# A change to a kernel

A Trainium2 kernel in raw Bass. Each change is traced through the code before it is run; then its result is given, and at the end why.

## The inputs

From the reference program:

~~~python
kernel_name = 'mk_gps_d2_gnn_r8_1495c2'
~~~

The reference program's inputs, by name, type and shape:

~~~text
x: float32 [6250, 256]
src: int32 [200000]
dst: int32 [200000]
edge_type_8: int32 [200000]
node_type_4: int32 [6250]
L0_gnn_k_linears: float32 [4, 256, 256]
L0_gnn_q_linears: float32 [4, 256, 256]
L0_gnn_v_linears: float32 [4, 256, 256]
L0_gnn_a_linears: float32 [4, 256, 256]
L0_gnn_relation_att: float32 [8, 4, 64, 64]
L0_gnn_relation_msg: float32 [8, 4, 64, 64]
L0_gnn_relation_pri: float32 [8, 4]
L0_gnn_skip: float32 [4]
L0_mix_Wqkv: float32 [1536, 256]
L0_mix_Wout: float32 [256, 512]
L0_mix_bout: float32 [256]
L0_ffn_attention_mask: float32 [8, 1, 1, 512]
L0_ffn_wr: float32 [256, 1]
L0_ffn_br: float32 [1]
L0_ffn_w1: float32 [256, 1024]
L0_ffn_b1: float32 [1024]
L0_ffn_w2: float32 [1024, 256]
L0_ffn_b2: float32 [256]
L1_gnn_W1: float32 [256, 64]
L1_gnn_b1: float32 [64]
L1_gnn_g1: float32 [64]
L1_gnn_be1: float32 [64]
L1_gnn_W2: float32 [64, 2]
L1_gnn_b2: float32 [2]
L1_gnn_g2: float32 [2]
L1_gnn_be2: float32 [2]
L1_gnn_Wd: float32 [2, 256]
L1_gnn_bd: float32 [256]
L1_mix_w_norm1: float32 [256]
L1_mix_w_qkv: float32 [256, 768]
L1_mix_w_out: float32 [256, 256]
L1_mix_b_out: float32 [256]
L1_mix_w_norm2: float32 [256]
L1_ffn_Wr: float32 [256, 8]
L1_ffn_br: float32 [8]
L1_ffn_W1: float32 [8, 256, 256]
L1_ffn_b1: float32 [8, 256]
L1_ffn_g1: float32 [8, 256]
L1_ffn_be1: float32 [8, 256]
L1_ffn_m1: float32 [8, 256]
L1_ffn_v1: float32 [8, 256]
L1_ffn_W2: float32 [8, 256, 256]
L1_ffn_b2: float32 [8, 256]
L1_ffn_g2: float32 [8, 256]
L1_ffn_be2: float32 [8, 256]
L1_ffn_m2: float32 [8, 256]
L1_ffn_v2: float32 [8, 256]
L1_ffn_Wo: float32 [8, 256, 256]
L1_ffn_bo: float32 [8, 256]
~~~

## The kernel

This version passes the check below. Parts that the changes do not touch are left out, as marked.

~~~python
from contextlib import ExitStack
import numpy as np
import concourse.bass as bass
# ... lines 4 to 9 stand in the diff
AX = mybir.AxisListType
P = 128
N = 6250
D = 256
E = 200000
NT = 50
NP = NT * P
NB = 50
BW = 126
RB = 13
T = RB * P
G = 8
GROUPS = 208
FULL = E // P
REST = E - FULL * P
NEG = -1.0e30
R, H, DK = 8, 4, 64
C_CNT, C_LAST, C_M, C_EX, C_V = 0, 1, 2, 6, 10
CW = C_V + D
NS = 52
# ... lines 30 to 36 left out
        self.eng, self.sem, self.n, self.base = eng, sem, 0, 0
    def done(self, ins):
        ins.then_inc(self.sem, 1)
        self.n += 1
        return ins
    def settle(self):
        self.eng.wait_ge(self.sem, self.base + self.n)
    def link(self, ins):
        self.done(ins)
        self.settle()
    def enter(self, i, per):
        self.outer, self.per = self.n, per
# ... lines 49 to 54 left out
def wait_after(eng, sems, i, s, back=0, per=1, less=0):
    j = s - back
    count = (i + j // len(sems) + 1) * per - less
    if not (isinstance(count, int) and count <= 0):
        eng.wait_ge(sems[j % len(sems)], count)
def wait_count(eng, sem, count):
    if not (isinstance(count, int) and count <= 0):
        eng.wait_ge(sem, count)
def in_turns(eng, groups, slots, parts, peeled=1):
# ... lines 64 to 77 left out
def index_tables(nc, sem, bank, c, dram, src, dst, etype, ntype):
    with ExitStack() as ctx:
        def sbt(name, shape, dt=F32):
            return ctx.enter_context(nc.sbuf_tensor(name, shape, dt))
        raw = sbt("raw_edges", [P, 4, RB, P], I32)
# ... lines 83 to 93 left out
        first = sbt("first_step", [P, NB])
        shift = sbt("tile_less_step", [P, NB])
        delta = sbt("delta", [P, 2, NB - 1])
        chosen = sbt("chosen", [P, RB, NB - 1])
# ... lines 98 to 100 left out
        slot_i = sbt("carry_slot_i", [P, 1], I32)
        tile_f = sbt("tile_f", [P, RB])
        tile_i = sbt("tile_i", [P, RB], I32)
        blk = sbt("blk", [P, RB])
        blk_i = sbt("blk_i", [P, RB], I32)
        st = sbt("step_rows", [P, RB, 5, P])
        rel = sbt("rel", [P, RB, P])
        inb = sbt("inb", [P, RB, P])
        rels = sbt("rels", [P, RB, P])
        mask = sbt("mask_s", [P, RB, P + 1])
        key = sbt("key", [P, RB])
# ... lines 112 to 117 stand in the diff
        tiles_i, tiles, first_tile = sbt("tiles_i", [P, 4], I32), sbt("tiles", [P, 4]), sbt("first_tile", [P, 4])
        base, fifty = sbt("base", [P, 4]), sbt("fifty", [P, 1])
        node, at = sbt("node_no", [P, NT]), sbt("at", [P, NT])
        at_i, at_of = sbt("at_i", [P, 3, NT], I32), sbt("at_of", [P, 2, NT])
        kind_f, kind_i = sbt("kind_f", [1, NS]), sbt("kind_i", [1, NS], I32)
        valid, order_f, order_i = sbt("valid", [P, NS]), sbt("order_f", [P, 2, NS]), sbt("order_i", [P, 2, NS], I32)
        place_hot = st[:].rearrange("p b c j -> p (b c j)")[:, 0:NT * P].rearrange("p (t n) -> p t n", n=P)
        tile_hot = cols[:].rearrange("p k c g -> p (k c g)")[:, 0:NT * NS].rearrange("p (t n) -> p t n", n=NS)
        types_cleared, types_in, tri_made, types_counted, types_spread, placed, sorted_, order_ready = (
            sem(x) for x in ("types_cleared", "types_in", "tri_made", "types_counted", "types_spread", "nodes_placed",
                             "nodes_sorted", "order_ready"))
        loaded, filled, dve, tabled, counted, spread = (sem(x) for x in (
# ... lines 130 to 136 stand in the diff
        def _(sp):
            sp.wait_ge(types_cleared, 1)
            sp.dma_start(types_i[0:N // NT, :], ntype.rearrange("(p t) -> p t", t=NT)).then_inc(types_in, 16)
            sp.wait_ge(filled, 3)
            for n, (a, off) in enumerate(((dst, 0), (dst, 1), (src, 0), (etype, 0))):
                sp.dma_start(raw[:, n, 0:12, :], a[off:off + 12 * P * P].rearrange("(b p j) -> p b j", p=P, j=P)).then_inc(loaded, 16)
                rows = FULL - 12 * P
                sp.dma_start(raw[0:rows, n, 12, :],
                             a[off + 12 * P * P:off + FULL * P].rearrange("(p j) -> p j", j=P)).then_inc(loaded, 16)
                sp.dma_start(raw[rows:rows + 1, n, 12, 0:REST - off],
                             a[FULL * P + off:E].rearrange("(a j) -> a j", a=1)).then_inc(loaded, 16)
            last = dst[0:FULL * P].rearrange("(t j) -> t j", j=P)[:, P - 1:P]
            sp.dma_start(prev_i[1:P, 0:1], last[0:P - 1, :], allow_slow_non_contiguous=True).then_inc(loaded, 16)
            for b in range(1, RB):
                rows = min(P, FULL - (b * P - 1))
                sp.dma_start(prev_i[0:rows, b:b + 1], last[b * P - 1:b * P - 1 + rows, :],
                             allow_slow_non_contiguous=True).then_inc(loaded, 16)
            sp.wait_ge(written, 1)
            sp.dma_start(dram["tile_rows"].rearrange("(b p) n -> p b n", p=P),
                         tab[:].rearrange("p b c j -> p b (c j)")).then_inc(tabled, 16)
# ... lines 157 to 165 left out
            sp.dma_start(dram["keys"].rearrange("(b p) -> p b", p=P), key[:], allow_slow_non_contiguous=True).then_inc(stored, 16)
            sp.dma_start(dram["blocks"].rearrange("(b p) -> p b", p=P), blk_i[:], allow_slow_non_contiguous=True).then_inc(stored, 16)
            sp.wait_ge(copied, RB)
            sp.dma_start(dram["cols"].rearrange("p k c g -> p (k c g)"),
# ... lines 170 to 176 stand in the diff
            v.memset(types_i[:], 9).then_inc(types_cleared, 1)
            v.memset(raw[:, 0:2, :, :], N).then_inc(filled, 1)
            v.memset(raw[:, 2:4, :, :], 0).then_inc(filled, 1)
            v.memset(prev_i[:], -1).then_inc(filled, 1)
            v.wait_ge(types_in, 16)
            v.wait_ge(c["ready"], c["n"])
            ch.done(v.tensor_scalar(fifty[:], c["pcol"][:], float(NT), 1.0, ALU.mult, ALU.add))
            ch.link(v.tensor_copy(types[:], types_i[:]))
            ch.done(v.tensor_scalar(node[:], c["iota"][:, 0:NT], fifty[:], None, ALU.add))
# ... lines 186 to 190 left out
                ch.done(v.tensor_tensor_scan(rank[:, n, :], is_type[:, n, :], c["zero"][:, 0:NT], 0.0, ALU.add, ALU.add))
# ... lines 192 to 197 left out
            ch.link(v.tensor_tensor_scan(first_tile[:], tiles[:], c["zero"][:, 0:4], 0.0, ALU.add, ALU.add))
            ch.link(v.tensor_tensor(first_tile[:], first_tile[:], tiles[:], ALU.subtract))
            ch.done(v.tensor_scalar(kind_f[:], c["iota"][0:1, 0:NS], first_tile[0:1, 1:2], None, ALU.is_ge))
            ch.link(v.scalar_tensor_tensor(base[:], first_tile[:], float(P), bank[4][:, 0:4], ALU.mult, ALU.add))
            ch.done(v.scalar_tensor_tensor(kind_f[:], c["iota"][0:1, 0:NS], first_tile[0:1, 2:3], kind_f[:], ALU.is_ge, ALU.add))
            ch.link(v.tensor_tensor(rank[:], rank[:], base[:].unsqueeze(2).broadcast_to([P, 4, NT]), ALU.add))
            ch.done(v.scalar_tensor_tensor(kind_f[:], c["iota"][0:1, 0:NS], first_tile[0:1, 3:4], kind_f[:], ALU.is_ge, ALU.add))
# ... lines 205 to 212 left out
            ch.done(v.tensor_tensor(tile_hot, c["iota"][:, 0:NS].unsqueeze(1).broadcast_to([P, NT, NS]),
                                    at_of[:, 1, :].unsqueeze(2).broadcast_to([P, NT, NS]), ALU.is_equal))
            ch.done(v.tensor_tensor(place_hot, c["iota"][:].unsqueeze(1).broadcast_to([P, NT, P]),
                                    at_of[:, 0, :].unsqueeze(2).broadcast_to([P, NT, P]), ALU.is_equal))
            ch.settle()
            v.tensor_tensor(tile_hot, tile_hot, node[:].unsqueeze(2).broadcast_to([P, NT, NS]), ALU.mult).then_inc(placed, 1)
# ... lines 219 to 230 left out
            ch.done(v.tensor_scalar(edge_of[:], c["iota"][:, 0:NB - 1].unsqueeze(1).broadcast_to([P, RB, NB - 1]),
                                    float(BW), float(BW), ALU.mult, ALU.add))
# ... lines 233 to 248 left out
            ch.link(v.tensor_tensor_scan(first[:], wide[:], c["zero"][:, 0:NB], 0.0, ALU.add, ALU.add))
# ... lines 250 to 272 left out
            v.tensor_copy(tile_i[:], tile_f[:]).then_inc(ready, 1)
            ch.done(v.tensor_copy(slot_i[:], c["pcol"][:]))
# ... lines 275 to 298 left out
            ch.link(v.scalar_tensor_tensor(key[:], st[:, :, 0, 0], 1.0, cin[:], ALU.add, ALU.mult))
            v.tensor_scalar(key[:], key[:], -1.0, None, ALU.add).then_inc(inblock, 1)
            for b in range(RB):
                v.wait_ge(turned, b + 1)
                k0, k1 = b * P // G, (b + 1) * P // G
                for x in range(5):
                    o = (ends if x % 2 else cols)[:, k0:k1, x // 2, :]
                    if x < 2:
                        o = o.bitcast(I32)
                    ch.done(v.tensor_copy(o, bank[2 * (b % 2) + x // 4][:, (x % 4) * P:(x % 4 + 1) * P]
# ... lines 309 to 314 stand in the diff
            g.affine_select(out=tri[:], in_=c["ones"][:], compare_op=ALU.is_gt, fill=0.0, base=0, pattern=[[1, P]],
                            channel_multiplier=-1).then_inc(tri_made, 1)
            g.wait_ge(ready, 1)
            g.wait_ge(sorted_, 1)
            g.wait_ge(tabled, 16)
            for b in range(RB):
                g.indirect_dma_start(out=st[:, b, :, :].rearrange("p c j -> p (c j)"), out_offset=None,
                                     in_=dram["tile_rows"],
                                     in_offset=bass.IndirectOffsetOnAxis(ap=tile_i[:, b:b + 1].bitcast(U32), axis=0)
                                     ).then_inc(gathered, 16)
        @block.tensor
        def _(t):
            t.wait_ge(c["ready"], c["n"])
# ... lines 328 to 330 left out
            t.matmul(bank[4][:, 4:8], c["ones"][:], of_type[:], start=True, stop=True).then_inc(types_spread, 1)
            t.wait_ge(placed, 1)
# ... lines 333 to 336 left out
            t.matmul(bank[0][:, 0:NB], c["ones"][:], later[:], start=True, stop=True).then_inc(spread, 1)
            t.wait_ge(gathered, 16 * RB)
            t.wait_ge(inblock, 1)
            for b in range(RB):
# ... lines 341 to 344 left out
                ins.then_inc(turned, 1)
def constants(nc, sb, sem):
    ident = sb("ident", [P, P])
    iota_i = sb("iota_i", [P, P], I32)
    iota = sb("iota", [P, P])
    pcol_i = sb("pcol_i", [P, 1], I32)
    pcol = sb("pcol", [P, 1])
    tile_no_i = sb("tile_no_i", [P, RB], I32)
    tile_no = sb("tile_no", [P, RB])
    ones = sb("ones", [P, P])
    zero = sb("zero", [P, 512])
    made, ready = sem("iotas_made"), sem("constants_ready")
    with nc.Block() as block:
        @block.gpsimd
        def _(g):
            g.memset(ident[:], 0.0).then_inc(made, 1)
            g.iota(iota_i[:], pattern=[[1, P]], base=0, channel_multiplier=0).then_inc(made, 1)
            g.iota(pcol_i[:], pattern=[[0, 1]], base=0, channel_multiplier=1).then_inc(made, 1)
            g.iota(tile_no_i[:], pattern=[[P, RB]], base=0, channel_multiplier=1).then_inc(made, 1)
            g.wait_ge(made, 4)
            g.affine_select(out=ident[:], in_=ident[:], compare_op=ALU.not_equal, fill=1.0, base=0,
                            pattern=[[-1, P]], channel_multiplier=1).then_inc(ready, 1)
        @block.vector
        def _(v):
            v.wait_ge(made, 4)
            v.tensor_copy(iota[:], iota_i[:]).then_inc(ready, 1)
            v.tensor_copy(pcol[:], pcol_i[:]).then_inc(ready, 1)
            v.tensor_copy(tile_no[:], tile_no_i[:]).then_inc(ready, 1)
            v.memset(ones[:], 1.0).then_inc(ready, 1)
            v.memset(zero[:], 0.0).then_inc(ready, 1)
    return dict(ident=ident, iota=iota, pcol=pcol, tile_no=tile_no, ones=ones, zero=zero, ready=ready, n=6)
LT = 5
def layernorm_turned(nc, sem, name, bank, c, x_dram, xt, xn_dram=None):
    with ExitStack() as ctx:
        def sbt(nm, shape, dt=F32):
            return ctx.enter_context(nc.sbuf_tensor(f"{name}_{nm}", shape, dt))
        def pair(nm):
            return [sem(f"{name}_{nm}{s}") for s in range(2)]
        groups = NT // LT
# ... lines 384 to 390 left out
        x_in, stats_made, var_ready, sd_ready, rs_ready, xn_ready, turned, taken, stored = (
# ... lines 392 to 394 left out
        block = ctx.enter_context(nc.Block())
        rows = x_dram.rearrange("(g t p) d -> g p t d", p=P, t=LT)
        @block.sync
        def _(sp):
            with sp.Fori(0, groups // 2) as i:
                for s in range(2):
                    sp.wait_ge(xn_ready[s], i * LT)
                    sp.dma_start(x[:, s], rows[bass.ds(i * 2 + s, 1)].rearrange("g p t d -> (g p) t d")
                                 ).then_inc(x_in[s], 16)
# ... lines 404 to 447 left out
        def _(a):
            a.wait_ge(eps_ready, 1)
            with a.Fori(0, groups // 2) as i:
                for s in range(2):
                    a.wait_ge(var_ready[s], i * LT + LT)
                    a.wait_ge(rs_ready[s], i)
                    a.activation(sd[:, s, :], mv[:, s, :, 1], ACT.Sqrt, bias=eps[:]).then_inc(sd_ready[s], 1)
# ... lines 455 to 470 left out
        def sbt(nm, shape, dt=F32):
            return ctx.enter_context(nc.sbuf_tensor(f"nt_{nm}", shape, dt))
        def sems(*names):
            return (sem(f"nt_{n}") for n in names)
# ... lines 475 to 499 left out
        order_in, w_in, wm_in, zeroed, w_turned, w_made, wm_turned, wo_turned, wm_ready = sems(
            "order_in", "w_in", "wm_in", "zeroed", "w_turned", "w_made", "wm_turned", "wo_turned", "wm_ready")
        eps_ready, stats_made, var_ready, sd_ready, inverted, rs_ready, xn_ready, x_turned, xt_taken = sems(
            "eps_ready", "stats_made", "var_ready", "sd_ready", "inverted", "rs_ready", "xn_ready", "x_turned", "xt_taken")
        picked, q_made, q_taken, kv_made, kv_taken, table_made, low_taken, high_taken = sems(
            "picked", "q_made", "q_taken", "kv_made", "kv_taken", "table_made", "low_taken", "high_taken")
        projected, halves_taken, squared, ss_ready, sdm_ready, paired, roots, normed, summed = sems(
            "projected", "halves_taken", "squared", "ss_ready", "sdm_ready", "paired", "roots", "normed", "summed")
# ... lines 508 to 512 left out
        q_stored, stored = ([sem(f"nt_{n}{s}") for s in range(2)] for n in ("q_stored", "stored"))
        LOADS = 6 + 1 + 8
        block = ctx.enter_context(nc.Block())
# ... lines 516 to 691 left out
            v.tensor_copy(rsm[:, 0, 0:2], c["ones"][:, 0:2]).then_inc(dots_ready, 1)
            v.wait_ge(m2_made, 1)
            ch.link(v.tensor_copy(m2[:], psum[:, 0:4, 0:D]))
            v.tensor_copy(rsm[:, 1, 0:2], c["ones"][:, 0:2]).then_inc(m2_ready, 1)
# ... lines 696 to 826 left out
SLOTS = 4
# ... lines 828 to 840 left out
    CHUNK = 16
    with ExitStack() as ctx:
        def sbt(nm, shape, dt=F32):
            return ctx.enter_context(nc.sbuf_tensor(f"ae_{nm}", shape, dt))
        def slots(nm):
            return [sem(f"ae_{nm}{s}") for s in range(SLOTS)]
# ... lines 847 to 860 left out
        blocks = step_sums[0:1].rearrange("p m n -> p (m n)")[:, 0:T // 2].bitcast(I32)
        packed_f = step_sums[0:1].rearrange("p m n -> p (m n)")[:, T // 2:T // 2 + T // G]
        packed = sbt("packed", [1, T // G], I32)
        less_p = sbt("less_partition", [P, 1])
        q_in, blocks_in, cleared, place_ready = (sem(f"ae_{n}") for n in ("q_in", "blocks_in", "cleared", "place_ready"))
        pack_chain, packed_ready = sem("ae_pack_chain"), sem("ae_packed_ready")
        rows_in, loaded, gathered, node_hot, expanded, scored, turned = (
            slots(n) for n in ("rows_in", "loaded", "gathered", "node_hot", "expanded", "scored", "turned"))
        maxed, back, exps, weighted, edge_hot, marked = (
            slots(n) for n in ("maxed", "back", "exps", "weighted", "edge_hot", "marked"))
# ... lines 871 to 876 left out
        block = ctx.enter_context(nc.Block())
# ... lines 878 to 888 left out
            def rows(i):
                for s in range(SLOTS):
                    k = i * SLOTS + s
                    wait_count(sp, expanded[s], i)
                    sp.dma_start(oht[:, s, :], dram["rel_rows"][bass.ds(k * G, G)].rearrange("g n -> (g n)")
                                 .unsqueeze(0).broadcast_to([P, G * P])).then_inc(rows_in[s], 16)
                    wait_count(sp, weighted[s], i * 2)
                    sp.dma_start(mk[:, s, :], dram["mask"][bass.ds(k * G, G)].rearrange("g h n -> (g h) n")
                                 ).then_inc(loaded[s], 16)
# ... lines 898 to 988 left out
            v.tensor_scalar(less_p[:], c["pcol"][:], -1.0, None, ALU.mult).then_inc(place_ready, 1)
# ... lines 990 to 1063 left out
            def look_up(i, s):
                at[:] = [t.snap(x) for x in blocks_of(t, packed, i * SLOTS + s)]
# ... lines 1066 to 1105 left out
        def sbt(nm, shape, dt=F32):
            return ctx.enter_context(nc.sbuf_tensor(f"mc_{nm}", shape, dt))
        row = sbt("row", [P, CW])
# ... lines 1109 to 1115 left out
        dab, ab, add = sbt("dab", [P, 2, H]), sbt("ab", [P, 2, H]), sbt("add", [P, CW])
        zrow = sbt("zrow", [NP - NB * BW, CW])
        (rows_in, keys_in, zeroed, zstored, dve, indexed, node_in, merged, scattered, tri_made) = (
            sem(f"mc_{n}") for n in ("rows_in", "keys_in", "zeroed", "zstored", "dve", "indexed", "node_in", "merged",
                                     "scattered", "tri_made"))
        m_ready, m_turned, mt_ready, m_spread, dw_ready, w_ready, scaled, added, dab_ready, ab_ready = (
            sem(f"mc_{n}") for n in ("m_ready", "m_turned", "mt_ready", "m_spread", "dw_ready", "w_ready", "scaled",
                                     "added", "dab_ready", "ab_ready"))
        gate = sem("mc_gate")
        block = ctx.enter_context(nc.Block())
# ... lines 1126 to 1211 left out
        def _(a):
            with a.Fori(0, RB) as b:
                a.wait_ge(dw_ready, b + 1)
                a.activation(w[:], dw[:], ACT.Exp).then_inc(w_ready, 1)
                a.wait_ge(dab_ready, b * 2 + 2)
                a.activation(ab[:], dab[:], ACT.Exp).then_inc(ab_ready, 1)
# ... lines 1218 to 1231 left out
        def sbt(nm, shape, dt=F32):
            return ctx.enter_context(nc.sbuf_tensor(f"aa_{nm}", shape, dt))
        def sems(*names):
            return (sem(f"aa_{n}") for n in names)
        S = 8
# ... lines 1237 to 1241 left out
        rows = sbt("rows", [P, S, CW])
# ... lines 1243 to 1249 left out
        order_in, w_in, sg_ready, wa_ready, agg_ready, turned, aggt_ready, made, out_ready, zeroed = sems(
            "order_in", "w_in", "sg_ready", "wa_ready", "agg_ready", "turned", "aggt_ready", "made", "out_ready", "zeroed")
        bounded, inverted, biased, cnt_in, sd_ready, dinv_ready = sems(
            "bounded", "inverted", "biased", "cnt_in", "sd_ready", "dinv_ready")
        rows_in, xr_in, xs_in, stored = ([sem(f"aa_{n}{s}") for s in range(S)] for n in ("rows_in", "xr_in", "xs_in", "stored"))
        block = ctx.enter_context(nc.Block())
# ... lines 1256 to 1295 left out
        def _(a):
            a.wait_ge(w_in, 64)
            a.activation(sg[:], skip[:], ACT.Sigmoid).then_inc(sg_ready, 1)
            for j in range(NS):
                a.wait_ge(turned, j + 1)
                wait_count(a, made, j - S + 1)
                a.activation(aggt[:, j % S].rearrange("p c n -> p (c n)"), bank[j % 4][:, 0:D], ACT.Copy).then_inc(aggt_ready, 1)
            a.wait_ge(cnt_in, 16)
            a.activation(dinv[:], cnt[:], ACT.Sqrt, bias=c["ones"][:, 0:1]).then_inc(sd_ready, 1)
# ... lines 1305 to 1375 left out
    PER = 6
    with ExitStack() as ctx:
        def sbt(nm, shape, dt=F32):
            return ctx.enter_context(nc.sbuf_tensor(f"rf_{nm}", shape, dt))
        def sems(*names):
            return (sem(f"rf_{n}") for n in names)
# ... lines 1382 to 1550 left out
            def evict(k):
                v.wait_ge(y_made, k + 1)
                v.tensor_tensor(y[:, k, :], bank[4 + k % 2][:, 0:D], b2[:], ALU.add).then_inc(y_taken, 1)
# ... lines 1554 to 1584 left out
HID = 64
# ... lines 1586 to 1596 left out
        def sbt(nm, shape, dt=F32):
            return ctx.enter_context(nc.sbuf_tensor(f"lp_{nm}", shape, dt))
# ... lines 1599 to 1620 left out
        def _(sp):
            sp.dma_start(wf[:], w1.rearrange("(c p) n -> p c n", p=P)).then_inc(w_in, 16)
            def load(i, s):
                wait_after(sp, xn_ready, i, s, 2, per=LT)
                sp.dma_start(x[:, s], rows[i * 2 + s]).then_inc(x_in[s], 16)
            spelled_out(groups, 2, ((0, load),))
# ... lines 1627 to 1729 left out
        def sbt(nm, shape, dt=F32):
            return ctx.enter_context(nc.sbuf_tensor(f"g1_{nm}", shape, dt))
        def sems(*names):
            return (sem(f"g1_{n}") for n in names)
        def slots(nm):
            return [sem(f"g1_{nm}{s}") for s in range(S)]
# ... lines 1736 to 2035 left out
        def sbt(nm, shape, dt=F32):
            return ctx.enter_context(nc.sbuf_tensor(f"{name}_{nm}", shape, dt))
        def sems(*names):
            return (sem(f"{name}_{n}") for n in names)
# ... lines 2040 to 2050 left out
        def _(sp):
            if not on_chip:
                sp.dma_start(h[:], sums_in.rearrange("(t p) n -> p t n", p=P)).then_inc(w_in, 16)
                sp.dma_start(o[:], own.rearrange("(t p) n -> p t n", p=P)).then_inc(w_in, 16)
            for n, x in enumerate(w):
                sp.dma_start(vec[:, n, :], x.unsqueeze(0).broadcast_to([P, W])).then_inc(w_in, 16)
            if w_next is not None:
                sp.dma_start(wnx[:].rearrange("p a b -> p (a b)"),
                             w_next.rearrange("a b -> (a b)").unsqueeze(0).broadcast_to([P, W * 2])).then_inc(w_in, 16)
        @block.gpsimd
        def _(g):
            g.iota(node[:], pattern=[[P, NT]], base=0, channel_multiplier=1).then_inc(iota_made, 1)
        @block.tensor
        def _(t):
            for n in range(2):
                t.wait_ge(part_ready, n + 1)
                t.matmul(bank[0][:, 0:W], c["ones"][:], part[:], start=True, stop=True).then_inc(mean_made, 1)
        @block.scalar
        def _(a):
            a.wait_ge(var_ready, 1)
            a.activation(sd[:], part[:], ACT.Sqrt, bias=eps[:]).then_inc(sd_ready, 1)
# ... lines 2072 to 2110 left out
def layernorm_with_graph(nc, sem, name, bank, c, r_dram, zn, w_graph, xt, x_out):
    with ExitStack() as ctx:
        def sbt(nm, shape, dt=F32):
            return ctx.enter_context(nc.sbuf_tensor(f"{name}_{nm}", shape, dt))
# ... lines 2115 to 2133 left out
        def _(sp):
            for n in range(2):
                sp.dma_start(vec[:, n, :], w_graph[n].unsqueeze(0).broadcast_to([P, D])).then_inc(w_in, 16)
            def load(i, s):
                k = i * 2 + s
                wait_after(sp, xn_ready, i, s, 3, per=LT)
                wait_count(sp, stored[k % 3], k // 3 * 16)
                sp.dma_start(x[:, k % 3], rows[k]).then_inc(x_in[k % 3], 16)
            spelled_out(groups, 2, ((0, load),))
        @block.gpsimd
        def _(g):
            def store(i, s):
                k = i * 2 + s
                g.wait_ge(added[k % 3], (k // 3 + 1) * 2 * LT)
                g.dma_start(out[k], x[:, k % 3]).then_inc(stored[k % 3], 16)
            spelled_out(groups, 2, ((0, store),))
            for s in range(3):
                g.wait_ge(stored[s], (groups - s + 2) // 3 * 16)
        @block.vector
        def _(v):
# ... lines 2154 to 2172 left out
            def normalise(i, s):
# ... lines 2174 to 2177 left out
                wait_after(v, turned, i, s, 2)
                for n in range(LT):
                    v.tensor_scalar(xn[:, s, n, :], x[:, k % 3, n, :], mv[:, s, n, 0:1], rs[:, s, n:n + 1],
                                    ALU.subtract, ALU.mult).then_inc(xn_ready[s], 1)
# ... lines 2182 to 2185 left out
        def _(a):
            a.wait_ge(eps_ready, 1)
            def root(i, s):
                wait_after(a, var_ready, i, s, per=LT)
                wait_after(a, rs_ready, i, s, 2)
                a.activation(sd[:, s, :], mv[:, s, :, 1], ACT.Sqrt, bias=eps[:]).then_inc(sd_ready[s], 1)
            def take(i, s):
                wait_after(a, turned, i, s)
                first = (i * 2 + s) * LT * P
                for cc in range(2):
                    for n in range(3):
                        w = min(2, LT - 2 * n)
                        a.activation(xt[:, cc, first + 2 * n * P:first + (2 * n + w) * P].rearrange("p (t n) -> p t n", n=P),
                                     bank[3 * s + n][:, 0:w * D].rearrange("p (t c n) -> p t c n", c=2, n=P)[:, :, cc, :],
                                     ACT.Copy).then_inc(taken[s], 1)
            spelled_out(groups, 2, ((0, root), (-2, take)))
        @block.tensor
        def _(t):
            def turn(i, s):
                wait_after(t, taken, i, s, 2, per=6)
                for n in range(LT):
                    wait_after(t, xn_ready, i, s, per=LT, less=LT - 1 - n)
                    for cc in range(2):
                        ins = t.transpose(bank[3 * s + n // 2][:, (n % 2) * D + cc * P:(n % 2) * D + (cc + 1) * P],
                                          xn[:, s, n, cc * P:(cc + 1) * P], c["ident"][:])
                ins.then_inc(turned[s], 1)
# ... lines 2212 to 2349 stand in the diff
    with ExitStack() as ctx:
        def sbt(nm, shape, dt=F32):
            return ctx.enter_context(nc.sbuf_tensor(f"em_{nm}", shape, dt))
        def sems(*names):
            return (sem(f"em_{n}") for n in names)
# ... lines 2355 to 2365 left out
        w_in, bn_in, dve, eps_ready, root_ready, fac_ready, fac_turned, affine_ready = sems(
            "w_in", "bn_in", "dve", "eps_ready", "root_ready", "fac_ready", "fac_turned", "affine_ready")
        logits_made, logits_biased, logits_turned, logits_taken, centred, exped, x_in_sem, started = sems(
            "logits_made", "logits_biased", "logits_turned", "logits_taken", "centred", "exped", "x_in", "started")
        h1_made, h1_taken, h2_made, h2_taken, y_made, y_added, stored = sems(
# ... lines 2371 to 2373 left out
        rows = x_in.rearrange("(t p) d -> p t d", p=P)
        ROW_LAST = N - (NT - 2) * P
        @block.sync
        def _(sp):
# ... lines 2378 to 2381 left out
            sp.dma_start(br[:], w["br"].unsqueeze(1), allow_slow_non_contiguous=True).then_inc(w_in, 16)
# ... lines 2383 to 2387 left out
            with sp.Fori(0, NI) as i:
                sp.wait_ge(started, i * 2)
                sp.dma_start(x[:], rows[:, bass.ds(i * 2, 2), :]).then_inc(x_in_sem, 16)
        @block.gpsimd
        def _(g):
            with g.Fori(0, NI - 1) as i:
                g.wait_ge(y_added, i * 2 * NE + 2 * NE)
                g.dma_start(out[bass.ds(i * 2 * P, 2 * P), :].rearrange("(t p) d -> p t d", p=P), o[:]).then_inc(stored, 16)
            g.wait_ge(y_added, NI * 2 * NE)
            g.dma_start(out[(NT - 2) * P:N, :], o[0:ROW_LAST, 0, :]).then_inc(stored, 16)
            g.wait_ge(stored, 16 * NI)
# ... lines 2399 to 2448 left out
        def _(a):
# ... lines 2450 to 2460 left out
            with a.Fori(0, NI) as i:
                for e in range(NE + 1):
                    for layer, f, made, taken, read, b, h in ((0, e, h1_made, h1_taken, h2_made, 0, h1),
# ... lines 2464 to 2468 left out
                        for cc in range(2):
                            k = 2 * f + cc
                            ins = a.activation(h[:, f % 2, cc, :], bank[b + f % 2][:, cc * 2 * P:(cc + 1) * 2 * P], ACT.Relu,
                                               bias=affine[:, layer, 1, k:k + 1], scale=affine[:, layer, 0, k:k + 1])
# ... lines 2473 to 2522 left out
def stage(build, nc, *args):
    taken = []
    def sem(name):
        taken.append(nc.alloc_semaphore(name=name))
        return taken[-1]
# ... lines 2528 to 2531 left out
def graph_network(nc, args, out):
    def scratch(name, shape, dt=F32):
        return nc.dram_tensor(name, shape, dt).ap()
# ... lines 2535 to 2538 left out
    dram = dict(
        tile_rows=scratch("tile_rows", (T, 5 * P)), rel_rows=scratch("rel_rows", (T, P)),
        mask=scratch("run_ends", (T, H, P + 1)), keys=scratch("carry_keys", (T,)), blocks=scratch("step_blocks", (T,), I32),
        cols=scratch("edge_columns", (P, T // G, 3, G)), ends=scratch("edge_ends", (P, T // G, 2, G)), table=scratch("edge_table", (R * N, 2 * D)),
# ... lines 2543 to 2549 stand in the diff
    with ExitStack() as ctx:
        def sb(name, shape, dt=F32):
            return ctx.enter_context(nc.sbuf_tensor(name, shape, dt))
        psum = ctx.enter_context(nc.psum_tensor("psum", [P, 8, 512], F32))
# ... lines 2554 to 2557 left out
        zt, zs, zn = (sb(n, [P, NT, 2]) for n in ("zt", "zs", "zn"))
# ... lines 2559 to 2595 left out
~~~

## The check

Each version is built for the chip and then run in the instruction-level simulator with its race detector on. The run must end, and the outputs must be finite and agree with the reference within bounds. A version can fail by a data race, a semaphore race, a deadlock, NaN or inf, wrong values, a read of memory that it has not written, or a refusal by the build. The simulator fills memory that was never written with NaN and refuses most reads of bytes that still belong to an earlier tile. The race detector takes semaphore waits and drains, with what follows from them, as order. Queue order serves between TensorE's matmuls and transposes, except in the row-tile case below; on another engine it does not order a compute instruction's write after an earlier compute instruction's read, whatever the distance. It also counts as data races, when nothing orders them, two engines on one PSUM bank and 32-partition quadrant, reads included; two matmuls from different row tiles of one tiling mode into one bank and quadrant; and two Pool instructions in which different Q7 cores both read or both write the same 16 partitions, the cores being counted from each operand's start partition. A wait on an engine's compute instruction covers its earlier compute instructions. Most reads of SBUF or PSUM bytes last written under another tensor's name are refused, padding included.

## Change 1, to the kernel above

~~~diff
--- before.py
+++ after.py
@@ -4,6 +4,7 @@
 from concourse import mybir
 F32 = mybir.dt.float32
 I32 = mybir.dt.int32
+BF16 = mybir.dt.bfloat16
 U32 = mybir.dt.uint32
 ALU = mybir.AluOpType
 ACT = mybir.ActivationFunctionType
@@ -112,6 +113,7 @@
         cin = sbt("cin", [P, RB])
         cols = sbt("cols_s", [P, T // G, 3, G], F32)
         ends = sbt("ends_s", [P, T // G, 2, G], F32)
+        low = sbt("low", [P, RB, P], BF16)
         types_i, types = sbt("types_i", [P, NT], I32), sbt("types_f", [P, NT])
         is_type, rank = sbt("is_type", [P, 4, NT]), sbt("rank", [P, 4, NT])
         of_type, tri = sbt("of_type", [P, 4]), sbt("earlier", [P, P])
@@ -130,7 +132,7 @@
             "edges_loaded", "edges_filled", "index_chain", "tile_rows_written", "tiles_counted", "tile_counts_spread"))
         ready, gathered, turned, copied, stored = (sem(x) for x in (
             "step_tiles_ready", "step_rows_gathered", "columns_turned", "columns_copied", "tables_stored"))
-        written = sem("tile_rows_ready")
+        written, low_ready = sem("tile_rows_ready"), sem("low_ready")
         inblock = sem("block_columns_ready")
         block = ctx.enter_context(nc.Block())
         @block.sync
@@ -170,7 +172,9 @@
                          cols[:].rearrange("p k c g -> p (k c g)")).then_inc(stored, 16)
             sp.dma_start(dram["ends"].rearrange("p k c g -> p (k c g)"),
                          ends[:].rearrange("p k c g -> p (k c g)")).then_inc(stored, 16)
-            sp.wait_ge(stored, 16 * (8 + RB))
+            sp.wait_ge(low_ready, 1)
+            sp.dma_start(dram["low"].rearrange("(b p) j -> p b j", p=P), low[:]).then_inc(stored, 16)
+            sp.wait_ge(stored, 16 * (9 + RB))
         @block.vector
         def _(v):
             ch = Chain(v, dve)
@@ -309,6 +313,9 @@
                                           .rearrange("p (k g) -> p k g", g=G)))
                 ch.settle()
                 v.tensor_copy(tile_f[:, 0:1], slot[:]).then_inc(copied, 1)
+            ch.link(v.tensor_copy(raw[:, 0], st[:, :, 1, :]))
+            ch.link(v.tensor_scalar(raw[:, 1], raw[:, 0], P - 1, None, ALU.bitwise_and))
+            v.tensor_copy(low[:], raw[:, 1]).then_inc(low_ready, 1)
         @block.gpsimd
         def _(g):
             g.wait_ge(c["ready"], c["n"])
@@ -2212,138 +2219,199 @@
             spelled_out(groups, 2, ((0, turn),))
 def gcn_edges_narrow(nc, sem, psum, bank, c, dram, zt, sums):
     W = 2
-    S = 2
-    groups = -(-(FULL + 1) // (G * S)) * S
+    S = 4
+    ROWS = 8
+    PER = 4
+    COLS = W * NT
+    CHUNK = PER * PER
+    CT = 32
     with ExitStack() as ctx:
         def sbt(nm, shape, dt=F32):
             return ctx.enter_context(nc.sbuf_tensor(f"gn_{nm}", shape, dt))
-        def slots(nm):
-            return [sem(f"gn_{nm}{s}") for s in range(S)]
-        ends = sbt("ends", [P, RB, 2, P])
-        ends_i = sbt("ends_i", [P, RB, 2, P], I32)
-        part_i = sbt("part_i", [P, RB, 2, P], I32)
-        tiles, places = sbt("tiles", [P, RB, 2, P]), sbt("places", [P, RB, 2, P])
-        cols = sbt("cols", [P, 3, T])
-        row = sbt("row", [P, S, G * P])
-        tile_hot = sbt("tile_hot", [P, S, 2, G, NT])
+        def sems(*names):
+            return (sem(f"gn_{n}") for n in names)
+        ends = sbt("ends", [P, GROUPS, 2, G])
+        tile_i, tile = sbt("tile_i", [P, GROUPS, G], I32), sbt("tile", [P, GROUPS, G])
+        zc, rest = sbt("zc", [P, W, NT]), sbt("rest", [P, 2, W, NT])
+        z3 = sbt("z3", [P, 3, W, NT], BF16)
+        row = sbt("row", [P, ROWS, G * P], BF16)
+        hot = sbt("hot", [P, S, G * P], BF16)
+        picked = sbt("picked", [P, S, G, W, NT])
+        pair = sbt("pair", [P, S, G, CT])
         place = sbt("place", [P, S, G, P])
-        picked = sbt("picked", [P, G, NT, W])
-        pair = sbt("pair", [P, G, W])
-        spread = sbt("spread", [P, S, G, NT, W])
-        less_p = sbt("less_partition", [P, 1])
-        ends_in, chain, split, turned, kept, low_stored, less_ready, ready, summed = (
-            sem(f"gn_{n}") for n in ("ends_in", "chain", "split", "turned", "kept", "low_stored", "less_ready", "ready",
-                                     "summed"))
-        row_in, row_hot, tiles_far, tiles_hot, place_hot, looked_up, chosen, paired, spread_made, added = (
-            slots(n) for n in ("row_in", "row_hot", "tiles_far", "tiles_hot", "place_hot", "looked_up", "chosen", "paired",
-                               "spread_made", "added"))
+        out = sbt("out", [P, 2, PER * P])
+        turned = sbt("turned", [P, RB, P])
+        blk_i, blk = sbt("blk_i", [P, RB], I32), sbt("blk", [P, RB])
+        odd_i, odd = sbt("odd_i", [P, 1], I32), sbt("odd", [P, 1])
+        block_hot, of_channel = sbt("block_hot", [P, RB, NB]), sbt("of_channel", [P, RB, W, NB])
+        res, tiles = sbt("res", [W * NB, P]), sbt("tiles", [NT, W, P])
+        ends_in, blocks_in, chain, cleared, tiles_ready, z_ready, channels_ready = sems(
+            "ends_in", "blocks_in", "chain", "cleared", "tiles_ready", "z_ready", "channels_ready")
+        row_hot, looked_up, picks_made, paired, far, placed, scattered, evicted = sems(
+            "row_hot", "looked_up", "picks_made", "paired", "far", "placed", "scattered", "evicted")
+        joined, res_ready, zeroed, res_stored, tiles_in, tiles_turned = sems(
+            "joined", "res_ready", "zeroed", "res_stored", "tiles_in", "tiles_turned")
+        row_in = [sem(f"gn_row_in{s}") for s in range(ROWS)]
+        kept = [sem(f"gn_kept{s}") for s in range(2)]
+        back = [sem(f"gn_back{s}") for s in range(2)]
         block = ctx.enter_context(nc.Block())
+        EVICTIONS = GROUPS // PER
         @block.sync
         def _(sp):
-            sp.dma_start(ends[:].rearrange("p b c j -> p b (c j)"),
-                         dram["tile_rows"].rearrange("(b p) n -> p b n", p=P)[:, :, 0:2 * P]).then_inc(ends_in, 16)
-            sp.wait_ge(split, 1)
-            sp.dma_start(dram["low"].rearrange("(b p) j -> p b j", p=P), places[:, :, 1, :]).then_inc(low_stored, 16)
-            sp.wait_ge(low_stored, 16)
-            with sp.Fori(0, groups // S) as i:
-                for s in range(S):
-                    sp.wait_ge(looked_up[s], i)
-                    sp.dma_start(row[:, s, :], dram["low"][bass.ds((i * S + s) * G, G)].rearrange("g n -> (g n)")
-                                 .unsqueeze(0).broadcast_to([P, G * P])).then_inc(row_in[s], 16)
+            def rows(k):
+                wait_count(sp, row_hot, k - ROWS + 1)
+                sp.dma_start(row[:, k % ROWS, :], dram["low"][k * G:(k + 1) * G, :].rearrange("g n -> (g n)").unsqueeze(0)
+                             .broadcast_to([P, G * P])).then_inc(row_in[k % ROWS], 16)
+            def keep(m):
+                sp.wait_ge(evicted, m + 1)
+                for n in range(PER):
+                    sp.dma_start(dram["pair_sums"].rearrange("(m k q c) n -> m q c k n", k=PER, q=PER, c=W)[m, n],
+                                 out[CT * n:CT * n + W, m % 2].rearrange("c (k n) -> c k n", k=PER)).then_inc(kept[m % 2], 16)
+            def bring_back(x):
+                for n in range(2):
+                    sp.wait_ge(kept[n], (x + 1) * PER // 2 * PER * 16)
+                sp.dma_start(turned[:, x, :], dram["pair_sums"][x * P:(x + 1) * P, :]).then_inc(back[x % 2], 16)
+            sp.dma_start(ends[:].rearrange("p k c g -> p (k c g)"), dram["ends"].rearrange("p k c g -> p (k c g)")).then_inc(ends_in, 16)
+            for k in range(ROWS):
+                rows(k)
+            sp.dma_start(blk_i[:], dram["blocks"].rearrange("(x p) -> p x", p=P), allow_slow_non_contiguous=True
+                         ).then_inc(blocks_in, 16)
+            sp.dma_start(dram["narrow"][:, NB * BW:NP], c["zero"][0:W, 0:NP - NB * BW]).then_inc(zeroed, 16)
+            for k in range(GROUPS):
+                if k + ROWS < GROUPS:
+                    rows(k + ROWS)
+                if k % PER == PER - 1 and k >= 2 * PER:
+                    keep(k // PER - 2)
+                if k % CHUNK == CHUNK - 1 and k >= 2 * CHUNK:
+                    bring_back(k // CHUNK - 2)
+            keep(EVICTIONS - 2)
+            keep(EVICTIONS - 1)
+            bring_back(RB - 2)
+            bring_back(RB - 1)
+            sp.wait_ge(res_ready, 1)
+            for n in range(W):
+                sp.dma_start(dram["narrow"][n, 0:NB * BW].rearrange("(b p) -> b p", p=BW), res[n * NB:(n + 1) * NB, 0:BW]
+                             ).then_inc(res_stored, 16)
+            sp.wait_ge(zeroed, 16)
+            sp.wait_ge(res_stored, 32)
+            sp.dma_start(tiles[:], dram["narrow"].rearrange("c (t p) -> t c p", p=P)).then_inc(tiles_in, 16)
         @block.scalar
         def _(a):
-            a.wait_ge(less_ready, 1)
-            def hot(i, s):
-                wait_after(a, row_in, i, s, per=16)
-                a.activation(row[:, s, :], row[:, s, :], ACT.Square, bias=less_p[:]).then_inc(row_hot[s], 1)
-                wait_after(a, row_hot, i, s, per=2, less=1)
-                a.activation(row[:, s, :], row[:, s, :], ACT.Relu, bias=c["ones"][:, 0:1], scale=-1.0
-                             ).then_inc(row_hot[s], 1)
-                both = tile_hot[:, s].rearrange("p x n t -> p (x n t)")
-                wait_after(a, tiles_far, i, s, per=2)
-                a.activation(both, both, ACT.Square).then_inc(tiles_hot[s], 1)
-                wait_after(a, tiles_hot, i, s, per=2, less=1)
-                a.activation(both, both, ACT.Relu, bias=c["ones"][:, 0:1], scale=-1.0).then_inc(tiles_hot[s], 1)
-            in_turns(a, groups, S, ((0, hot),))
-        @block.gpsimd
-        def _(g):
-            g.wait_ge(ready, 1)
-            def distance(i, s):
-                wait_after(g, spread_made, i, s, S)
-                first = (i * S + s) * G
-                for x in range(2):
-                    g.tensor_tensor(tile_hot[:, s, x], c["iota"][:, 0:NT].unsqueeze(1).broadcast_to([P, G, NT]),
-                                    cols[:, x, bass.ds(first, G)].unsqueeze(2).broadcast_to([P, G, NT]), ALU.subtract
-                                    ).then_inc(tiles_far[s], 1)
-            in_turns(g, groups, S, ((0, distance),))
-        @block.tensor
-        def _(t):
-            t.wait_ge(split, 1)
-            for b in range(RB):
-                if b >= 2:
-                    t.wait_ge(kept, b - 1)
-                for x, a in enumerate((tiles[:, b, 0, :], tiles[:, b, 1, :], places[:, b, 0, :])):
-                    ins = t.transpose(bank[b % 2][:, x * P:(x + 1) * P], a, c["ident"][:])
-                ins.then_inc(turned, 1)
-            t.wait_ge(kept, RB)
-            t.matmul(bank[6], c["zero"][:, 0:P], c["zero"][:], start=True, stop=False, skip_group_check=True)
-            def look_up(i, s):
-                wait_after(t, row_hot, i, s, per=2)
-                wait_after(t, chosen, i, s, S, per=2)
+            def distances(k):
+                wait_count(a, scattered, k - S + 1)
                 for n in range(G):
-                    ins = t.matmul(bank[2 * s + n // 4][:, (n % 4) * NT * W:(n % 4 + 1) * NT * W], row[:, s, n * P:(n + 1) * P],
-                                   zt[:].rearrange("p t c -> p (t c)"), start=True, stop=True)
-                ins.then_inc(looked_up[s], 1)
-            def scatter(i, s):
-                wait_after(t, spread_made, i, s)
-                wait_after(t, place_hot, i, s)
-                for n in range(G):
-                    ins = t.matmul(bank[6][:, 0:NT * W], place[:, s, n, :], spread[:, s, n].rearrange("p t c -> p (t c)"),
-                                   start=False, stop=False, skip_group_check=True)
-                ins.then_inc(added[s], 1)
-            in_turns(t, groups, S, ((1, look_up), (0, scatter)))
-            for s in range(S):
-                t.wait_ge(added[s], groups // S)
-            t.sem_inc(summed, 1)
+                    a.activation(place[:, k % S, n, :], c["iota"][:], ACT.Square, bias=ends[:, k, 1, n:n + 1], scale=-1.0
+                                 ).then_inc(far, 1)
+            def places(k):
+                a.wait_ge(far, (k + 1) * G)
+                a.activation(place[:, k % S], place[:, k % S], ACT.Relu, bias=c["ones"][:, 0:1], scale=-1.0).then_inc(placed, 1)
+            def evict(m):
+                a.wait_ge(scattered, (m + 1) * PER)
+                if m >= 2:
+                    a.wait_ge(kept[m % 2], m // 2 * PER * 16)
+                a.activation(out[:, m % 2, :], bank[4 + m % 2], ACT.Copy).then_inc(evicted, 1)
+            a.wait_ge(ends_in, 16)
+            distances(0)
+            distances(1)
+            places(0)
+            for k in range(GROUPS):
+                if k + 2 < GROUPS:
+                    distances(k + 2)
+                if k + 1 < GROUPS:
+                    places(k + 1)
+                if k % PER == 1 and k > PER:
+                    evict(k // PER - 1)
+            evict(EVICTIONS - 1)
         @block.vector
         def _(v):
             ch = Chain(v, chain)
-            v.tensor_scalar(less_p[:], c["pcol"][:], -1.0, None, ALU.mult).then_inc(less_ready, 1)
+            def row_hots(k):
+                v.wait_ge(row_in[k % ROWS], (k // ROWS + 1) * 16)
+                wait_count(v, looked_up, k - S + 1)
+                v.tensor_scalar(hot[:, k % S, :], row[:, k % ROWS, :], c["pcol"][:], None, ALU.is_equal).then_inc(row_hot, 1)
+            def pick(k):
+                v.wait_ge(looked_up, k + 1)
+                for n in range(G):
+                    v.scalar_tensor_tensor(picked[:, k % S, n], c["iota"][:, 0:NT].unsqueeze(1).broadcast_to([P, W, NT]),
+                                           tile[:, k, n:n + 1], bank[k % 2 * 2 + n // 4][:, n % 4 * COLS:(n % 4 + 1) * COLS]
+                                           .rearrange("p (c t) -> p c t", c=W), ALU.is_equal, ALU.mult).then_inc(picks_made, 1)
+            def total(k):
+                v.wait_ge(picks_made, (k + 1) * G)
+                wait_count(v, scattered, k - S + 1)
+                v.tensor_reduce(pair[:, k % S, :, 0:W], picked[:, k % S], AX.X, ALU.add).then_inc(paired, 1)
+            v.memset(pair[:], 0.0).then_inc(cleared, 1)
+            ch.done(v.tensor_copy(odd_i[:], c["pcol"][:]))
+            ch.link(v.tensor_copy(zc[:], zt[:].rearrange("p t c -> p c t")))
+            ch.done(v.tensor_scalar(odd_i[:], odd_i[:], 1, None, ALU.bitwise_and))
+            ch.link(v.tensor_copy(z3[:, 0], zc[:]))
+            ch.done(v.tensor_copy(odd[:], odd_i[:]))
+            ch.link(v.tensor_tensor(rest[:, 0], zc[:], z3[:, 0], ALU.subtract))
+            ch.link(v.tensor_copy(z3[:, 1], rest[:, 0]))
+            ch.link(v.tensor_tensor(rest[:, 1], rest[:, 0], z3[:, 1], ALU.subtract))
+            v.tensor_copy(z3[:, 2], rest[:, 1]).then_inc(z_ready, 1)
+            row_hots(0)
+            row_hots(1)
             v.wait_ge(ends_in, 16)
-            ch.link(v.tensor_copy(ends_i[:], ends[:]))
-            ch.link(v.tensor_scalar(part_i[:], ends_i[:], 7, None, ALU.logical_shift_right))
-            ch.link(v.tensor_copy(tiles[:], part_i[:]))
-            ch.link(v.scalar_tensor_tensor(places[:], tiles[:], float(-P), ends[:], ALU.mult, ALU.add))
-            v.tensor_copy(ends[:, 0, 0, 0:1], tiles[:, 0, 0, 0:1]).then_inc(split, 1)
-            for b in range(RB):
-                v.wait_ge(turned, b + 1)
-                v.tensor_copy(cols[:, :, b * P:(b + 1) * P], bank[b % 2][:, 0:3 * P].rearrange("p (c n) -> p c n", c=3)
-                              ).then_inc(kept, 1)
-            v.wait_ge(kept, RB)
-            v.tensor_copy(ends[:, 0, 0, 0:1], tiles[:, 0, 0, 0:1]).then_inc(ready, 1)
-            def choose(i, s):
-                first = (i * S + s) * G
-                wait_after(v, looked_up, i, s)
-                wait_after(v, tiles_hot, i, s, per=2)
-                wait_after(v, paired, i, s, 1)
+            ch.link(v.tensor_scalar(tile_i[:], ends[:, :, 0, :].bitcast(I32), 7, None, ALU.logical_shift_right))
+            v.tensor_copy(tile[:], tile_i[:]).then_inc(tiles_ready, 1)
+            v.wait_ge(tiles_ready, 1)
+            v.wait_ge(cleared, 1)
+            for k in range(GROUPS):
+                pick(k)
+                if k + 2 < GROUPS:
+                    row_hots(k + 2)
+                total(k)
+                if k == 8:
+                    v.wait_ge(blocks_in, 16)
+                    ch.link(v.tensor_copy(blk[:], blk_i[:]))
+                    ch.link(v.tensor_tensor(block_hot[:], c["iota"][:, 0:NB].unsqueeze(1).broadcast_to([P, RB, NB]),
+                                            blk[:].unsqueeze(2).broadcast_to([P, RB, NB]), ALU.is_equal))
+                    ch.link(v.tensor_scalar(of_channel[:, :, 1, :], block_hot[:], odd[:], None, ALU.mult))
+                    v.tensor_tensor(of_channel[:, :, 0, :], block_hot[:], of_channel[:, :, 1, :], ALU.subtract
+                                    ).then_inc(channels_ready, 1)
+            v.wait_ge(joined, 1)
+            v.tensor_copy(res[:], bank[6][0:W * NB, 0:P]).then_inc(res_ready, 1)
+            v.wait_ge(tiles_turned, 1)
+            v.tensor_copy(sums[:].rearrange("p t c -> p c t"), bank[7][:, 0:W * 64].rearrange("p (c t) -> p c t", c=W)[:, :, 0:NT])
+        @block.tensor
+        def _(t):
+            def look_up(k):
+                t.wait_ge(row_hot, k + 1)
+                wait_count(t, picks_made, (k - 1) * G)
+                for n in range(G):
+                    for x in range(3):
+                        ins = t.matmul(bank[k % 2 * 2 + n // 4][:, n % 4 * COLS:(n % 4 + 1) * COLS], hot[:, k % S, n * P:(n + 1) * P],
+                                       z3[:, x].rearrange("p c t -> p (c t)"), start=x == 0, stop=x == 2)
+                ins.then_inc(looked_up, 1)
+            def scatter(k):
+                m = k // PER
+                t.wait_ge(paired, k + 1)
+                t.wait_ge(placed, k + 1)
+                wait_count(t, evicted, m - 1)
                 for h in range(2):
-                    v.tensor_tensor(picked[:, 4 * h:4 * h + 4], bank[2 * s + h][:, 0:4 * NT * W]
-                                    .rearrange("p (n t c) -> p n t c", t=NT, c=W),
-                                    tile_hot[:, s, 1, 4 * h:4 * h + 4].unsqueeze(3).broadcast_to([P, 4, NT, W]), ALU.mult
-                                    ).then_inc(chosen[s], 1)
-                wait_after(v, added, i, s, S)
-                v.tensor_tensor(place[:, s], c["iota"][:].unsqueeze(1).broadcast_to([P, G, P]),
-                                cols[:, 2, bass.ds(first, G)].unsqueeze(2).broadcast_to([P, G, P]), ALU.is_equal
-                                ).then_inc(place_hot[s], 1)
-                wait_after(v, chosen, i, s, per=2)
-                wait_after(v, spread_made, i, s, 1)
-                v.tensor_reduce(pair[:], picked[:].rearrange("p n t c -> p n c t"), AX.X, ALU.add).then_inc(paired[s], 1)
-                wait_after(v, paired, i, s)
-                v.tensor_tensor(spread[:, s], tile_hot[:, s, 0].unsqueeze(3).broadcast_to([P, G, NT, W]),
-                                pair[:].unsqueeze(2).broadcast_to([P, G, NT, W]), ALU.mult).then_inc(spread_made[s], 1)
-            in_turns(v, groups, S, ((0, choose),))
-            v.wait_ge(summed, 1)
-            v.tensor_copy(sums[:].rearrange("p t c -> p (t c)"), bank[6][:, 0:NT * W])
+                    for q in range(PER):
+                        n = 2 * q + h
+                        ins = t.matmul(bank[4 + m % 2][CT * q:CT * (q + 1), k % PER * P:(k % PER + 1) * P], pair[:, k % S, n, :],
+                                       place[:, k % S, n, :], start=h == 0, stop=h == 1)
+                ins.then_inc(scattered, 1)
+            t.wait_ge(z_ready, 1)
+            look_up(0)
+            for k in range(GROUPS):
+                if k + 1 < GROUPS:
+                    look_up(k + 1)
+                if k:
+                    scatter(k - 1)
+            scatter(GROUPS - 1)
+            t.wait_ge(channels_ready, 1)
+            for x in range(RB):
+                t.wait_ge(back[x % 2], (x // 2 + 1) * 16)
+                ins = t.matmul(bank[6][0:W * NB, 0:P], of_channel[:, x].rearrange("p c b -> p (c b)"), turned[:, x, :],
+                               start=x == 0, stop=x == RB - 1)
+            ins.then_inc(joined, 1)
+            t.wait_ge(tiles_in, 16)
+            for n in range(W):
+                ins = t.transpose(bank[7][:, n * 64:n * 64 + NT], tiles[:, n, :], c["ident"][0:NT, 0:NT])
+            ins.then_inc(tiles_turned, 1)
 NE = 8
 EPS_EXP = 1e-3
 def expert_mixture(nc, sem, psum, bank, c, xt, w, x_in, out):
@@ -2543,7 +2611,8 @@
         q=scratch("queries", (NP, D)), sums=scratch("node_sums", (NP, CW)), carry=scratch("carried", (T, CW)),
         order=scratch("node_order", (P, 2, NS), I32), valid=scratch("valid_nodes", (P, NS)),
         kinds=scratch("tile_types", (NS,), I32), x_sorted=scratch("x_sorted", (NS * P, D)),
-        xt_kept=scratch("xt_kept", (P, 2, NS * P)), low=scratch("source_places", (T, P)))
+        xt_kept=scratch("xt_kept", (P, 2, NS * P)), low=scratch("source_places", (T, P), BF16), pair_sums=scratch("pair_sums", (T, P)),
+        narrow=scratch("narrow_sums", (2, NP)))
     x1, x2, x3 = (scratch(f"x{n + 1}", (NP, D)) for n in range(3))
     xn1, xn2 = scratch("xn1", (NP, D)), scratch("xn2", (NP, D))
     r3, y1, s1 = scratch("r3", (NP, D)), scratch("y1", (NP, HID)), scratch("s1", (NP, HID))
~~~

### Trace

1. Hunks in order.
- `BF16` is defined.
- `low` [P, 13, 128] bf16 is added to `index_tables`.
- Semaphore `low_ready` is added there.
- SP stores `low` to `dram["low"]`, and the final `stored` wait rises from 8+RB to 9+RB.
- Vector appends three instructions over `raw[:, 0]`, `raw[:, 1]` and `low`.
- `gcn_edges_narrow` is rewritten: new SBUF tensors, banks 0-3 for lookup, 4-5 for scatter, 6 for the join, 7 for transposes, and semaphore lists `row_in` (8), `kept` (2) and `back` (2).
- DRAM `low` becomes bf16; `pair_sums` (1664, 128) and `narrow` (2, 6400) are new.

2. `ch.link(v.tensor_copy(raw[:, 0], st[:, :, 1, :]))`. Both sides are [P, 13, 128]. The visible `raw` writes are long past, and the `ch.settle()` of the copy loop waits on Vector instructions far later than any Vector read of `raw`. Values masked with 127 are exact in bf16. The new store adds one 16 to `stored`, and 9+RB matches it. Whether step column 1 is still the plain source number depends on omitted lines; the old code used column 1 of `tile_rows` for its source lookup, which agrees.

3. Are two adjacent steps allowed in one sum? `scatter` adds steps 2q and 2q+1 of a group into one row pair, so they must share a block. 1563 tiles, 49 shared boundaries and at most 50 paddings give 1662, which fits T = 1664, and the attention stage keeps T//2 blocks. Even padding per block is consistent with this, though the lines that make it are omitted.

4. Row slots. `rows(k)` waits `row_hot` >= k-7, so slot k%8 is refilled after `row_hots(k-8)`. `row_in[k % ROWS]` has one DMA in flight at a time, because that Vector instruction itself waited for the previous 16. For k=0 the wait is 16, for k=8 it is 32, for k=207 it is 26*16. Sound.

5. Lookup. Banks are `k % 2 * 2 + n // 4`, columns up to 400 of 512. `look_up(k)` waits `picks_made` >= (k-1)*8, so picks of k-2, the same banks, are done. `hot` is rewritten after `looked_up` >= k-3. The starts in one bank are sequential, each group finished before the next clears bits. `pick(k)` rewrites `picked[:, k%4]`; `total(k-1)` had already waited for all picks of k-1, which covers `total(k-4)`. No race there.

6. Scatter. At m=0, `pair` gives M=32 at partitions 0, 32, 64 and 96 of bank 4, four 128-column pieces, so all of the bank is written before `evict(0)` reads it. The memset of `pair` fills columns 2-31. Scalar rewrites `place` after `scattered` >= k-3. `scatter(8)` waits `evicted` >= 1, `scatter(204)` waits 50. Bank reuse is ordered.

7. Deadlock? Scalar reaches `evict(0)` at k=5, needing `scattered` 4, already waited by `distances(7)`. `evict(2)` at k=13 needs `kept[0]` >= 64, from `keep(0)`, issued on SP at k=11 after `rows(19)` needs `row_hot` 12. Vector gives that at trip 9 after `looked_up` 10, which needs scatters only up to 7. At k=205 `evict(50)`, then `evict(51)`. `keep` runs 0..49 in the loop and 50, 51 after. The chain advances.

8. `kept`. `keep(m)` raises `kept[m % 2]` by 64 through four DMAs, and `evict(m)` waits for m//2*64 first. For m=4 that is 128, all of m=0 and m=2, before `keep(4)` can be issued. So the increments of different rounds never mix, and `bring_back(0)`, waiting 128 on each, knows the first four stores landed.

9. `back`. Is the same true here? `sp.dma_start(turned[:, x, :], ...).then_inc(back[x % 2], 16)` is issued at k=47 for x=0, k=63 for x=1, k=79 for x=2, up to k=207 for x=10, then 11 and 12. Between x=0 and x=2, SP waits on `row_hot`, `evicted` and `kept`; none of them is raised by the transfer of x=0. The only reader of `back` is TensorE, at the very end: `t.wait_ge(back[x % 2], (x // 2 + 1) * 16)`.

10. So on `back[0]` seven DMAs (x=0, 2, ..., 12) add 16 each with no wait on `back[0]` between them. Unless something else orders x=0 before x=2, TensorE's wait for 16 at x=0 can be met by increments of x=2, or by a mix, while x=0 has not fully landed; likewise 32 at x=2. Does the queue order help? The Trainium skill's DMA page says completion is not FIFO per issuing engine, and that two DMAs in flight sharing one semaphore can satisfy a threshold early. Two alternating semaphores separate only neighbours x and x+1. Only the last waits, 112 on `back[0]` and 96 on `back[1]`, are totals.

11. Could elapsed time hide it? About 32 groups lie between two uses, so in the simulator the data has very likely landed and values would be right. That is not an order by semaphores, which is what the race detector counts.

12. The tail. `bank[6][0:100, 0:128]` is accumulated over 13 turns, and `res` copies exactly it. `narrow` gets 50*126 = 6300 values per channel plus 100 zeros, and both are waited for before `tiles` is read. Transposes of [50, 128] go to bank 7 columns 0-49 and 64-113, and the final copy reads only those. `of_channel` is protected by `channels_ready`. Even rows carry channel 0, odd rows channel 1, matching the (k q c) layout.

13. Space in the rewritten stage falls: row 16384, place 16384, ends 13312, picked 12800 and the rest come to about 105 KiB against roughly 115 KiB before. `low` costs 3328 bytes in the index stage.

14. Weighing: slots, banks and counts close. The fault left is the shared `back` semaphores, on which an intermediate threshold can be met by different DMAs. It is present on every schedule as a missing order, while wrong values would need an unlucky one. The expected result is a semaphore race on `back`. The doubt is whether the detector treats these same-queue increments, far apart in time, as ordered.

Verdict before the run: it fails with a semaphore race (chance of passing: 36 in 100).

### Result

The version failed with a semaphore race.

~~~text
SemaphoreRace: SP (I-27452) increments semaphore 133:gn_back0 from 96 to 112 and is not ordered after PE (I-40758)'s wait for it >= 96, which can be met by SP (I-27436) (incremented it to 96) and also by this update: on hardware the wait may pass after either.
~~~

## Trying a fix

Steps 9 and 10 found it: SP's I-27452 is `bring_back(12)`, 96 to 112 on `gn_back0`; PE's I-40758 is the join's wait at x=10; I-27436 is `bring_back(10)`. A repair must wait for totals only, which needs no further semaphore.

~~~diff
--- before.py
+++ after.py
@@ -2404,6 +2404,7 @@
             scatter(GROUPS - 1)
             t.wait_ge(channels_ready, 1)
+            for n in range(2):
+                t.wait_ge(back[n], (RB - n + 1) // 2 * 16)
             for x in range(RB):
-                t.wait_ge(back[x % 2], (x // 2 + 1) * 16)
                 ins = t.matmul(bank[6][0:W * NB, 0:P], of_channel[:, x].rearrange("p c b -> p (c b)"), turned[:, x, :],
                                start=x == 0, stop=x == RB - 1)
~~~

TensorE now waits for 112 on `back[0]` and 96 on `back[1]`, the totals of seven and six loads, so no increment is left uncounted. No deadlock follows: all thirteen loads need only scatters that precede the join, and SP waits for `res_ready` after issuing them. No memory or semaphore is added. `kept` is ordered through `evict`. The remaining risk is a hidden fault in the tail, or wrong values resting on the left-out block padding. Chance of passing: 82 in 100.

The patched version passed the check.

The run confirms that the race on `back` is gone and that the check finds no second fault behind it; the patched version was not run on a chip. The patch cures the fault: both totals count every load. It gives up the overlap of the first join matmuls with the last loads. "A repair must wait for totals only" is too strong: thirteen semaphores, one per load, would also close it and keep that overlap.

## Why change 1 failed

For a wait for at least a count, an uncounted increment is safe if it is ordered after the wait or after the increments counted. The increment of `bring_back(12)` is ordered after neither TensorE's wait for 96 nor the landing of `bring_back(10)`. By the Trainium skill's DMA page a chip can be harmed: TensorE could read part of `turned[:, 10, :]` before its load has landed. Before the change there was no tensor `turned` and no join: sums gathered in `bank[6]`, and TensorE's final count preceded the copy.

The trace in hindsight. Steps 9 and 10 decided it, and their mechanism holds for x = 10 and x = 12. Step 10 gave the mechanism with x = 0 against x = 2, a pair that the message does not name.

Step 11 is false for the pair that the message names: x = 10 is issued at k = 207 and x = 12 right after the loop, with only `keep(50)`, `keep(51)` and `bring_back(11)` between them, not about 32 groups. Its "very likely landed" was a guess. Steps 2 and 3 rested on left-out lines: the meaning of step column 1 and the even padding per block.

The closing doubt is settled only in part: the detector does not take the named pair's same-queue increments as ordered, but that pair is issued close together. The patched version keeps the rest of the stage, so the closures of steps 4 to 8 stand in the simulator.

To carry over. When loads alternate over a few semaphores and the consumer waits for each in turn, check that the next load on a semaphore is ordered after the earlier one's landing or after the consumer's wait for it; otherwise the threshold between the two is not sound.
